# A change to a kernel

A Trainium2 kernel in raw Bass. Each change is traced through the code before it is run; then its result is given, and at the end why.

## The inputs

From the reference program:

~~~python
kernel_name = 'mk_hybrid_d1_jaxref_r8_e00b52'
~~~

The reference program's inputs, by name, type and shape:

~~~text
L0_attn_a_x: float32 [8, 512, 128]
L0_attn_a_w_qkv: float32 [3072, 128]
L0_attn_a_w_fproj: float32 [64, 32]
L0_attn_a_b_fproj: float32 [64]
L0_attn_a_w_out: float32 [128, 1024]
L0_attn_a_b_out: float32 [128]
L0_attn_b_wq: float32 [128, 128]
L0_attn_b_bq: float32 [128]
L0_attn_b_wk: float32 [128, 128]
L0_attn_b_bk: float32 [128]
L0_attn_b_wv: float32 [128, 128]
L0_attn_b_bv: float32 [128]
L0_attn_b_wo: float32 [128, 128]
L0_attn_b_bo: float32 [128]
L0_ffn_w1: float32 [512, 128]
L0_ffn_b1: float32 [512]
L0_ffn_w2: float32 [128, 512]
L0_ffn_b2: float32 [128]
~~~

## The kernel

This version passes the check below. Parts that the changes do not touch are left out, as marked.

~~~python
from contextlib import ExitStack
import numpy as np
import concourse.bass as bass
from concourse import mybir
F32 = mybir.dt.float32
F16 = mybir.dt.float16
BF16 = mybir.dt.bfloat16
ALU = mybir.AluOpType
ACT = mybir.ActivationFunctionType
AX = mybir.AxisListType
P = 128
BATCH, SEQ, DIM = 8, 512, 128
TOKENS = BATCH * SEQ
TILES = TOKENS // P
BLOCK = 512
TPB = BLOCK // P
BLOCKS = TOKENS // BLOCK
EPS = 1e-5
WSCALE = 64.0
A_HEADS, A_HEAD = 16, 64
A_INNER = A_HEADS * A_HEAD
A_PAIRS = A_HEADS // 2
# ... lines 23 to 27 left out
CHUNKS = SEQ // CHUNK
B_GROUPS = B_HEADS // 4
B_SCALE = float(B_HEAD) ** -0.5
HIDDEN = 512
HT = HIDDEN // P
def at_least(eng, sem, value):
    if not isinstance(value, int) or value > 0:
        eng.wait_ge(sem, value)
class Space:
    def __init__(self, nc, ctx, tag):
        self.nc, self.ctx, self.tag = nc, ctx, tag
    def sb(self, name, shape, dt):
        return self.ctx.enter_context(self.nc.sbuf_tensor(f"{self.tag}_{name}", shape, dt))
    def ps(self, name, shape):
        return self.ctx.enter_context(self.nc.psum_tensor(f"{self.tag}_{name}", shape, F32))
    def sem(self, name):
        return self.ctx.enter_context(self.nc.semaphore(f"{self.tag}_{name}"))
class Norm:
    def __init__(self, s, ident, minus_half, bank):
        self.ident, self.minus_half, self.bank = ident, minus_half, bank
# ... lines 48 to 53 left out
        self.normed = s.sb("normed", [P, TPB, DIM], F32)
# ... lines 55 to 59 left out
        self.turned = s.sem("turned")
        self.hi_ready = s.sem("xt_hi_ready")
        self.xt_ready = s.sem("xt_ready")
    def dve_moments(self, dve, n, x4):
        half, st = DIM // 2, self.stats
# ... lines 65 to 79 left out
    def pool_rstd(self, pool, n):
        pool.wait_ge(self.moments_ready, n + 1)
        pool.tensor_tensor(self.rstd[:], self.var_eps[:], self.minus_half[:, 0:TPB],
                           ALU.pow).then_inc(self.rstd_ready, 1)
    def dve_apply(self, dve, n, x4):
        dve.wait_ge(self.rstd_ready, n + 1)
        for t in range(TPB):
            dve.tensor_scalar(self.normed[:, t, :], x4[:, t, :], self.mean[:, t:t + 1], self.rstd[:, t:t + 1],
                              ALU.subtract, ALU.mult).then_inc(self.normed_ready, 1)
    def pe_turn(self, pe, n):
        pe.wait_ge(self.normed_ready, TPB * n + TPB)
        for t in range(TPB):
            last = pe.transpose(self.bank[:, t * P:(t + 1) * P], self.normed[:, t, :], self.ident[:])
        last.then_inc(self.turned, 1)
    def act_hi(self, act, n, hi):
        act.wait_ge(self.turned, n + 1)
        act.activation(hi, self.bank[:], ACT.Copy).then_inc(self.hi_ready, 1)
    def dve_lo(self, dve, n, hi, lo):
        dve.wait_ge(self.hi_ready, n + 1)
        dve.tensor_tensor(lo, self.bank[:], hi, ALU.subtract).then_inc(self.xt_ready, 1)
def three_products(pe, out, stat_hi, stat_lo, mov_hi, mov_lo, first=True, last=True):
    pe.matmul(out, stat_hi, mov_hi, start=first, stop=False)
# ... lines 102 to 112 stand in the diff
        self.b_four = s.sb("b_four", [P, 1], F32)
        self.b_out = s.sb("b_out", [P, DIM], F32)
        self.w1_raw = s.sb("w1_raw", [P, HT, DIM], F32)
        self.w1t_raw = s.sb("w1t_raw", [P, HIDDEN], F32)
        self.w2t_raw = s.sb("w2t_raw", [P, HT, DIM], F32)
        self.below = s.sb("below", [P, 2, HIDDEN], F16)
        self.w2_abs = s.sb("w2_abs", [P, HT, DIM], F32)
        self.mean_of_rows = s.sb("mean_of_rows", [P, P], F32)
        self.raw_b = {k: s.sb(f"w{k}_b_raw", [P, DIM], F32) for k in "kqvo"}
        self.bias_raw = s.sb("bias_raw", [2, 4, DIM], F32)
        self.bias_hi = s.sb("bias_hi", [2, 4, DIM], F16)
        self.second_row = s.sb("second_row", [2, 1], F32)
# ... lines 125 to 133 left out
        self.normed = s.sb("normed", [P, 2, TPB, DIM], F32)
        self.warm = s.sb("warm", [P, 1], F32)
        self.x_first_in = s.sem("x_first_in")
        self.x_rest_in = s.sem("x_rest_in")
        self.ident_in = s.sem("ident_in")
        self.four_in = s.sem("four_in")
# ... lines 140 to 145 stand in the diff
        self.stats_ready = s.sem("stats_ready")
        self.moment_steps = s.sem("moment_steps")
        self.moments_ready = s.sem("moments_ready")
# ... lines 149 to 151 left out
        self.turned = s.sem("turned")
        self.hi_ready = s.sem("xt_hi_ready")
        self.xt_ready = s.sem("xt_ready")
# ... lines 155 to 160 left out
        self.bias_added = s.sem("bias_added")
        self.other_hi_ready = s.sem("other_hi_ready")
        self.masks_ready = s.sem("masks_ready")
        self.alpha_summed = s.sem("alpha_summed")
        self.alpha_taken = s.sem("alpha_taken")
        self.bias_hi_ready = s.sem("bias_hi_ready")
        self.done = s.sem("done")
        self.to_split = [(t, wb[f"{k}_hi"], wb[f"{k}_lo"]) for k, t in self.raw_b.items()]
        self.LATER = 16 * (9 + len(self.raw_b))
# ... lines 170 to 178 stand in the diff
        sp.dma_start(self.w_raw[:, 0, :], d["w_a"][:, 0, :]).then_inc(self.w_first_in, 16)
        for to, name in ((self.fourier, "fourier"), (self.w_four, "w_four"), (self.b_four, "b_four")):
            sp.dma_start(to[:], d[name]).then_inc(self.four_in, 16)
# ... lines 182 to 189 stand in the diff
        for name, to in self.raw_b.items():
            sp.dma_start(to[:], d[f"w{name}_b"]).then_inc(self.later_in, 16)
        for to, name in ((self.bias_raw, "bias_b"), (self.second_row, "second_row"), (wb["own_rows"], "own_rows")):
# ... lines 193 to 199 stand in the diff
        dve.memset(self.minus_half[:], -0.5).then_inc(self.half_set, 1)
        dve.memset(self.power[:], -0.5).then_inc(self.half_set, 1)
        dve.memset(self.mean_of_rows[:], 1.0 / HIDDEN).then_inc(self.masks_ready, 1)
    def dve_stats(self, dve, blocks):
        for n in blocks:
            dve.wait_ge(self.x_first_in if n == 0 else self.x_rest_in, 16)
            for t in range(n * TPB, (n + 1) * TPB):
                dve.bn_stats(self.stats[:, t, :], self.x_all[:, t, :]).then_inc(self.stats_ready, 1)
    def dve_moments(self, dve, p):
        half, at, st = DIM // 2, self.part(p), self.stats
# ... lines 210 to 223 left out
    def pool_rstd(self, pool, p):
        at = self.part(p)
        pool.wait_ge(self.half_set, 2)
        pool.wait_ge(self.moments_ready, p + 1)
        pool.tensor_tensor(self.rstd[:, at], self.var_eps[:, at], self.power[:, at], ALU.pow).then_inc(self.rstd_ready, 1)
        pool.wait_ge(self.rstd_ready, p + 1)
        pool.tensor_tensor(self.shift[:, at], self.neg_mean[:, at], self.rstd[:, at],
                           ALU.mult).then_inc(self.shift_ready, 1)
    def dve_apply(self, dve, n):
        dve.wait_ge(self.rstd_ready, self.part_of(n) + 1)
        at_least(dve, self.turned, n - 1)
        for t in range(TPB):
# ... lines 236 to 245 stand in the diff
    def pe_turn(self, pe, n):
# ... lines 247 to 264 stand in the diff
        pool.wait_ge(self.normed_ready[n % 2], TPB * (n // 2) + TPB)
        x4 = self.x_block(n)
        pool.tensor_tensor(x4, x4, self.b_out[:].unsqueeze(1).to_broadcast([P, TPB, DIM]),
                           ALU.add).then_inc(self.bias_added, 1)
    def weights(self, n):
        return (self.w_raw[:, n, :],) + tuple(self.wa[k][:, n, :, :].rearrange("p k c -> p (k c)")
# ... lines 271 to 277 stand in the diff
    def pool_weights(self, pool, n):
        raw, hi, lo = self.weights(n)
        pool.wait_ge(self.w_hi_ready, n + 1)
        pool.wait_ge(self.w_scaled, n + 1)
        pool.tensor_tensor(lo, raw, hi, ALU.subtract).then_inc(self.w_split, 1)
    def pe_four(self, pe):
        pe.wait_ge(self.four_in, 16 * 3)
        pe.matmul(self.four_bank, self.w_four[:], self.fourier[:], start=True, stop=True).then_inc(self.four_mm, 1)
# ... lines 286 to 289 left out
    def dve_four(self, dve):
        dve.wait_ge(self.four_k_ready, 1)
        dve.tensor_scalar(self.wa["four"][:, 0, :], self.wa["four"][:, 1, :], A_SCALE, None,
                          ALU.mult).then_inc(self.four_q_ready, 1)
    def act_later(self, act):
        act.wait_ge(self.later_in, self.LATER)
        act.activation(self.bias_hi[:], self.bias_raw[:], ACT.Copy, scale=WSCALE).then_inc(self.bias_hi_ready, 1)
        for raw, hi, _ in self.to_split:
            act.activation(hi[:], raw[:], ACT.Copy, scale=WSCALE).then_inc(self.other_hi_ready, 1)
# ... lines 299 to 338 stand in the diff
    STEPS = BATCH * A_PAIRS
    UNITS = SEQ // P
    HQ = 2
    HEADCOLS = A_HEAD + 1
    with ExitStack() as ctx:
        s = Space(nc, ctx, "ah")
        cos_part = s.sb("cos_part", [P, 2, 2, SEQ], F32)
        sin_part = s.sb("sin_part", [P, 2, 2, SEQ], F32)
        rot_hi = s.sb("rot_hi", [P, 2, 2, SEQ], F16)
        rot_lo = s.sb("rot_lo", [P, 2, 2, SEQ], F16)
# ... lines 349 to 358 left out
        ot = s.sb("ot", [P, A_PAIRS, SEQ], F32)
        scores = s.ps("scores", [P, HQ, SEQ])
        turned = s.ps("turned", [P, 2, HQ, TPB, P])
# ... lines 362 to 370 stand in the diff
        partners_in = [s.sem("partners_in_q"), s.sem("partners_in_k")]
        sin_steps = [s.sem("sin_steps_q"), s.sem("sin_steps_k")]
        rotated = [s.sem("rotated_q"), s.sem("rotated_k")]
        rot_hi_ready = [s.sem("rot_hi_q"), s.sem("rot_hi_k")]
        rot_split = [s.sem("rot_split_q"), s.sem("rot_split_k")]
# ... lines 376 to 388 left out
        ot_copied = s.sem("ot_copied")
# ... lines 390 to 392 left out
        class Step:
            def __init__(self, number, residue, batch):
                self.number, self.residue, self.batch = number, residue, batch
            def ahead(self, by):
                at = self.residue + by
                return Step(self.number + by, at % A_PAIRS, self.batch + at // A_PAIRS)
            def there(self):
                return not isinstance(self.number, int) or 0 <= self.number < STEPS
            def first(self, n=1):
                return isinstance(self.number, int) and self.number < n
            def at(self, n):
                return isinstance(self.number, int) and self.number == n
            def sums(self):
                return self.number - 4
            def par(self):
                return self.residue % 2
            def tokens(self):
                return bass.ds(self.batch * SEQ, SEQ)
            def tile(self, t):
                return bass.ds(self.batch * SEQ + t * P, P)
            def pair(self):
                return slice(self.residue * P, (self.residue + 1) * P)
        MOVES = 16 * 4
        def at(n):
            return Step(n, n % A_PAIRS, n // A_PAIRS)
# ... lines 418 to 423 stand in the diff
            n, par = g.number, g.par()
            cos_of, sin_of = cos_part[:, par, which, :], sin_part[:, par, which, :]
            if n == 0:
                eng.wait_ge(prep.tables_in, 16 * 4)
            eng.wait_ge(partners_in[which], MOVES * n + MOVES)
            eng.tensor_tensor(sin_of, sin_of, sin[:, which, :], ALU.mult).then_inc(sin_steps[which], 1)
            eng.wait_ge(sin_steps[which], 2 * n + 1)
            if n == 0:
                eng.wait_ge(prep.four_k_ready, 1)
                eng.wait_ge(prep.four_q_ready, 1)
            eng.tensor_tensor(sin_of, sin_of, four[:, which, :], ALU.add).then_inc(sin_steps[which], 1)
# ... lines 435 to 440 stand in the diff
            def project(g, kind, ready):
                a = g.residue
                pe.wait_ge(prep.w_split, min(g.number, A_PAIRS - 1) + 1)
                pe.wait_ge(prep.xt_ready, g.batch + 1)
                three_products(pe, side[:], w_hi[:, a, kind, :], w_lo[:, a, kind, :], xt_hi[:, g.tokens()],
                               xt_lo[:, g.tokens()]).then_inc(ready, 1)
            def taken(which, n):
                pe.wait_ge(cos_taken[which], n + 1)
# ... lines 449 to 463 left out
            def project_v(g):
# ... lines 465 to 469 left out
                for t in range(TPB):
                    x = g.tile(t)
                    done = three_products(pe, side[:, t * P:(t + 1) * P], xt_hi[:, x], xt_lo[:, x],
                                          w_hi[:, a, V, :], w_lo[:, a, V, :])
                done.then_inc(proj_ready["v"], 1)
            def shift(g, u, own):
                n = 4 * g.number + u
                if own:
                    pe.wait_ge(shift_begun, n + 1)
# ... lines 479 to 487 stand in the diff
                half = P // 2
                for h in range(HQ):
                    r = h if own else 1 - h
                    rows = slice(r * half, (r + 1) * half)
                    done = pe.matmul(turned[:, u % 2, h, :, rows], neg_max[rows, u, h:h + 1].to_broadcast([half, P]),
# ... lines 493 to 496 left out
            def turned_score(g, u):
# ... lines 498 to 502 left out
                for i, (of_k, of_q) in enumerate(((rot_hi, rot_hi), (rot_hi, rot_lo), (rot_lo, rot_hi))):
                    for j in range(TPB):
                        for h in range(HQ):
                            rows = slice(h * A_HEAD, (h + 1) * A_HEAD)
                            done = pe.matmul(turned[:, u % 2, h, j, :], of_k[rows, par, 1, j * P:(j + 1) * P],
# ... lines 508 to 510 left out
            def score(g, u):
# ... lines 512 to 517 left out
                for h in range(HQ):
                    rows = slice(h * A_HEAD, (h + 1) * A_HEAD)
                    done = pe.matmul(scores[:, h, :], rot_hi[rows, par, 0, q], rot_hi[rows, par, 1, :], start=True,
                                     stop=True)
                done.then_inc(scores_ready, 1)
            def by_heads(g, u):
# ... lines 524 to 526 left out
                if to.there():
                    score(to, (u + 2) % 4)
                if g.there():
                    shift(g, u, True)
                    turned_score(g, u)
# ... lines 532 to 538 stand in the diff
                if u % 2 == 0:
                    at_least(pe, heads_ready, 2 * g.number + u // 2)
                for h in range(HQ):
                    to = pv[:, HQ * (u % 2) + h, :]
                    for j in range(TPB):
# ... lines 544 to 546 left out
                        done = pe.matmul(to[:, 0:HEADCOLS], p_lo, v_hi[:, par, j, h, :], start=False,
                                         stop=(j == TPB - 1))
                done.then_inc(pv_ready, 1)
            def turn_out(g):
# ... lines 551 to 555 left out
                    pe.wait_ge(x_added, g.sums() + 1)
                for t in range(TPB):
                    done = pe.transpose(side[:, t * P:(t + 1) * P], heads_out[:, g.par(), t, :], ident[:])
# ... lines 559 to 564 stand in the diff
                    tok = slice(t * P, (t + 1) * P)
                    for a in pairs:
                        done = pe.matmul(side[:, tok], ot[:, a, tok], wo[:, a, :], start=(a == pairs[0]),
                                         stop=(a == pairs[-1]))
                done.then_inc(sum_ready, 1)
            def step(g):
                last, nxt, later = g.ahead(-1), g.ahead(1), g.ahead(2)
# ... lines 572 to 581 left out
                if nxt.there():
                    project_v(nxt)
                by_heads(g, 2)
                if g.there():
                    values(g, 0)
# ... lines 587 to 614 stand in the diff
            def exps(g, u):
                n = 4 * g.number + u
                act.wait_ge(turned_ready, n + 1)
                act.activation(turned[:, u % 2, :, :, :], turned[:, u % 2, :, :, :], ACT.Exp).then_inc(exp_ready, 1)
# ... lines 619 to 649 left out
            def copy_out(g):
                act.wait_ge(proj_ready["ot"], g.number + 1)
                act.activation(ot[:, g.residue, :], side[:], ACT.Copy).then_inc(ot_copied, 1)
            def step(g):
                last, nxt, later = g.ahead(-1), g.ahead(1), g.ahead(2)
                for u, slot in enumerate(("q", "k")):
                    if nxt.there():
                        rotated_hi(nxt, u)
                    if later.there():
                        copy_full(later, u, slot)
# ... lines 660 to 665 stand in the diff
                    exps(g, 2)
                    probs_hi(g, 2)
                if last.there():
                    copy_out(last)
                if nxt.there():
# ... lines 671 to 709 stand in the diff
            def move_partners(n, which):
                sp.wait_ge(full_copied[which], n + 1)
                if n >= 2:
                    sp.wait_ge(rotated[which], n - 1)
                for h in range(HQ):
                    for half in range(2):
                        own = h * A_HEAD + half * A_HEAD // 2
                        other = h * A_HEAD + 1 - half
                        sp.dma_start(sin_part[own:own + A_HEAD // 2, n % 2, which, :],
                                     qk_full[other:(h + 1) * A_HEAD:2, which, :]).then_inc(partners_in[which], 16)
            prep.sp_loads(sp)
# ... lines 721 to 732 stand in the diff
                                   v_full[:].rearrange("p (a c) -> p a c", c=A_HEAD),
                                   v_hi[:, g.par(), :, :, 0:A_HEAD].rearrange("p t h c -> p (t h) c"),
                                   ALU.subtract).then_inc(v_split, 1)
            def step(g):
# ... lines 737 to 768 stand in the diff
            def times_cos(g, which, slot):
                n = g.number
                dve.wait_ge(proj_ready[slot], n + 1)
                if n == 0:
                    dve.wait_ge(prep.tables_in, 16 * 4)
                if not g.first(2):
                    dve.wait_ge(rot_split[which], n - 1)
                dve.tensor_tensor(cos_part[:, g.par(), which, :], side[:], cos[:, which, :],
                                  ALU.mult).then_inc(cos_taken[which], 1)
# ... lines 778 to 783 left out
            def probs_lo(g, u):
# ... lines 785 to 788 left out
                dve.tensor_tensor(pt_lo[:, u, :, :, :], turned[:, u % 2, :, :, :], pt_hi[:, u, :, :, :],
                                  ALU.subtract).then_inc(pt_split, 1)
            def normalise(g, half):
                n = 2 * g.number + half
                dve.wait_ge(pv_ready, 2 * n + 2)
                dve.reciprocal(inv_sum[:], pv[:, :, A_HEAD]).then_inc(inv_ready, 1)
                dve.wait_ge(inv_ready, n + 1)
                dve.tensor_tensor(
                    heads_out[:, g.par(), 2 * half:2 * half + 2, :].rearrange("p u (h c) -> p (u h) c", h=HQ),
# ... lines 798 to 804 stand in the diff
                x = x_all[:, of + tiles[0]:of + tiles[-1] + 1, :].rearrange("p t c -> p (t c)")
                dve.tensor_tensor(x, side[:, tiles[0] * P:(tiles[-1] + 1) * P], x, ALU.add).then_inc(x_added, 1)
            def step(g):
                last, nxt, later = g.ahead(-1), g.ahead(1), g.ahead(2)
                for u, slot in enumerate(("q", "k")):
# ... lines 810 to 819 left out
                if g.there():
                    probs_lo(g, 1)
                if nxt.there():
                    maxima(nxt, 0)
                if g.there():
# ... lines 825 to 834 stand in the diff
            dve.memset(v_hi[:], 1.0).then_inc(consts_set, 1)
            prep.dve_apply(dve, 0)
# ... lines 837 to 866 stand in the diff
        s = Space(nc, ctx, tag)
        self.x_all, self.w = x_all, w
        self.xt_hi = s.sb("xt_hi", [P, 2, BLOCK], F16)
        self.xt_lo = s.sb("xt_lo", [P, 2, BLOCK], F16)
        self.hidden = s.sb("hidden", [P, 2, HT, BLOCK], F32)
        self.up = banks[:, 0:HT, :]
        self.down = banks[:, HT + 1, :].rearrange("p (t c) -> p t c", t=TPB)
        self.norm = Norm(s, ident, minus_half, banks[:, HT, :])
        self.up_ready = s.sem("up_ready")
        self.gelu_ready = s.sem("gelu_ready")
        self.down_ready = s.sem("down_ready")
        self.bias_added = s.sem("bias_added")
        self.summed = s.sem("summed")
        self.stored = s.sem("stored")
# ... lines 881 to 887 left out
    def pe_turn(self, pe, n):
        self.norm.pe_turn(pe, n)
# ... lines 890 to 898 left out
    def pe_contract(self, pe, n):
        pe.wait_ge(self.gelu_ready, HT * n + HT)
        at_least(pe, self.summed, n)
        for t in range(TPB):
            tok = slice(t * P, (t + 1) * P)
            for j in range(HT):
                mm = pe.matmul(self.down[:, t, :], self.hidden[:, n % 2, j, tok], self.w["w2"][:, j, :],
# ... lines 906 to 913 left out
    def act_hi(self, act, n):
        self.norm.act_hi(act, n, self.xt_hi[:, n % 2, :])
# ... lines 916 to 926 left out
    def pool_rstd(self, pool, n):
        self.norm.pool_rstd(pool, n)
    def pool_bias(self, pool, n):
        pool.wait_ge(self.norm.normed_ready, TPB * n + TPB)
        x4 = self.x_block(n)
        pool.tensor_tensor(x4, x4, self.w["b2"][:].unsqueeze(1).to_broadcast([P, TPB, DIM]),
                           ALU.add).then_inc(self.bias_added, 1)
# ... lines 934 to 943 left out
    def dve_moments(self, dve, n):
        self.norm.dve_moments(dve, n, self.x_block(n))
    def dve_apply(self, dve, n):
        self.norm.dve_apply(dve, n, self.x_block(n))
    def dve_lo(self, dve, n):
        self.norm.dve_lo(dve, n, self.xt_hi[:, n % 2, :], self.xt_lo[:, n % 2, :])
# ... lines 950 to 964 left out
def after_first_attention(nc, x_all, ident, minus_half, w, wf, out):
# ... lines 966 to 968 left out
    HQ = 2
    ROWS = 32
# ... lines 971 to 973 left out
    with ExitStack() as ctx:
# ... lines 975 to 985 left out
        normed = s.sb("normed", [P, TPB, DIM], F32)
        xt_hi = s.sb("xt_hi", [P, SEQ], F16)
        xt_lo = s.sb("xt_lo", [P, SEQ], F16)
# ... lines 989 to 1028 left out
        turned = banks[:, HQ:2 * HQ, :].rearrange("p i (g k) -> p i g k", g=B_GROUPS)
        pv = banks[:, HT, :].rearrange("p (r k) -> p r k", r=4)
        back = banks[:, HT + 1, :].rearrange("p (r g e) -> p r g e", r=4, g=B_GROUPS)
        side = s.ps("side", [P, SEQ])
# ... lines 1033 to 1046 left out
        xt_ready = s.sem("xt_ready")
# ... lines 1048 to 1202 left out
            def values(b, par, u):
                c = u // 2
                if u == 0:
                    pe.wait_ge(v_columns, b + 1)
                pe.wait_ge(exp_ready, UNITS * b + u + 1)
                if u % 2 == 0:
                    at_least(pe, pv_copied, CHUNKS * b + c)
                for i, r in enumerate(unit_heads(u)):
                    for g in range(B_GROUPS):
                        mm = pe.matmul(pv[ROWS * g:ROWS * g + ROWS, r, :], v_cols[:, par, c, 4 * g + r, :],
                                       probs_t[:, u % 2, i, g, :], start=True, stop=True)
                mm.then_inc(pv_ready, 1)
# ... lines 1215 to 1604 left out
            def normalise(b, par, c):
                dve.wait_ge(back_ready, CHUNKS * b + c + 1)
                dve.reciprocal(inv_sum[:], back[:, :, :, B_HEAD].rearrange("p r g -> p g r")).then_inc(inv_ready, 1)
                dve.wait_ge(inv_ready, CHUNKS * b + c + 1)
                dve.tensor_tensor(heads_out[:, par, c, :].rearrange("p (g r e) -> p g r e", g=B_GROUPS, r=4),
                                  back[:, :, :, 0:B_HEAD].rearrange("p r g e -> p g r e"),
                                  inv_sum[:].unsqueeze(3).to_broadcast([P, B_GROUPS, 4, B_HEAD]),
                                  ALU.mult).then_inc(back_taken, 1)
# ... lines 1613 to 1722 left out
        x_all = s.sb("x_all", [P, TILES, DIM], F32)
        ident = s.sb("ident", [P, P], F32)
        minus_half = s.sb("minus_half", [P, TPB], F32)
        wf = {"sign1": s.sb("sign1", [P, HIDDEN], F16), "w2": s.sb("w2", [P, HT, DIM], F32),
              "alpha1": s.sb("alpha1", [P, HT], F32),
              "b1": s.sb("b1", [P, HT], F32), "b2": s.sb("b2", [P, DIM], F32)}
        wb = {f"{k}_{half}": s.sb(f"{k}_{half}", [P, DIM], F16) for k in "qkvo" for half in ("hi", "lo")}
        wb["bias_rows"] = s.sb("bias_rows", [P, 4, DIM], F16)
# ... lines 1731 to 1733 left out
            wa = {"xt_hi": a.sb("xt_hi", [P, TOKENS], F16), "xt_lo": a.sb("xt_lo", [P, TOKENS], F16),
                  "w_hi": a.sb("w_hi", [P, A_PAIRS, KINDS, P], F16), "w_lo": a.sb("w_lo", [P, A_PAIRS, KINDS, P], F16),
                  "wo": a.sb("wo", [P, A_PAIRS, DIM], F32),
                  "cos": a.sb("cos", [P, 2, SEQ], F32), "sin": a.sb("sin", [P, 2, SEQ], F32),
                  "four": a.sb("four", [P, 2, SEQ], F32)}
# ... lines 1739 to 1764 left out
    w1, w2 = f["ffn_w1"], f["ffn_w2"]
# ... lines 1766 to 1788 left out
~~~

## The check

Each version is built for the chip and then run in the instruction-level simulator with its race detector on. The run must end, and the outputs must be finite and agree with the reference within bounds. A version can fail by a data race, a semaphore race, a deadlock, NaN or inf, wrong values, a read of memory that it has not written, or a refusal by the build. The simulator fills memory that was never written with NaN and refuses most reads of bytes that still belong to an earlier tile.

## Change 1, to the kernel above

~~~diff
--- before.py
+++ after.py
@@ -102,11 +102,12 @@
     pe.matmul(out, stat_hi, mov_lo, start=False, stop=False)
     return pe.matmul(out, stat_lo, mov_hi, start=False, stop=last)
 class Prepare:
-    def __init__(self, nc, ctx, d, x_all, ident, minus_half, wa, wf, wb, turn_banks, four_bank, alpha_bank):
+    PARTS = ((0, 4), (4, 8), (8, 20), (20, 32))
+    def __init__(self, nc, ctx, d, x_all, ident, minus_half, wa, wf, wb, first_bank, side, four_bank):
         s = Space(nc, ctx, "p")
         self.d, self.x_all, self.ident, self.minus_half = d, x_all, ident, minus_half
         self.wa, self.wf, self.wb = wa, wf, wb
-        self.turn_banks, self.four_bank, self.alpha_bank = turn_banks, four_bank, alpha_bank
+        self.first_bank, self.side, self.four_bank = first_bank, side, four_bank
         self.w_raw = s.sb("w_raw", [P, A_PAIRS, KINDS * P], F32)
         self.fourier = s.sb("fourier", [2 * FREQS, SEQ], F32)
         self.w_four = s.sb("w_four", [2 * FREQS, P], F32)
@@ -140,6 +141,7 @@
         self.out_bias_in = s.sem("out_bias_in")
         self.tables_in = s.sem("tables_in")
         self.w_first_in = s.sem("w_first_in")
+        self.w_next_in = s.sem("w_next_in")
         self.w_rest_in = s.sem("w_rest_in")
         self.later_in = s.sem("later_in")
         self.half_set = s.sem("half_set")
@@ -170,9 +172,11 @@
     def x_block(self, n):
         return self.x_all[:, n * TPB:(n + 1) * TPB, :]
     def part_of(self, n):
-        return 0 if n == 0 else 1
+        return [first <= n * TPB < end for first, end in self.PARTS].index(True)
     def part(self, p):
-        return slice(0, TPB) if p == 0 else slice(TPB, TILES)
+        return slice(*self.PARTS[p])
+    def bank(self, n):
+        return self.first_bank if n == 0 else self.side
     def sp_loads(self, sp):
         d, wa, wf, wb = self.d, self.wa, self.wf, self.wb
         sp.dma_start(self.ident[:], d["ident"]).then_inc(self.ident_in, 16)
@@ -182,8 +186,12 @@
         for half in range(2):
             sp.dma_start(wa["cos"][:, half, :], d["cos"][half]).then_inc(self.tables_in, 16)
             sp.dma_start(wa["sin"][:, half, :], d["sin"][half]).then_inc(self.tables_in, 16)
+        sp.dma_start(self.w_raw[:, 1:4, :], d["w_a"][:, 1:4, :]).then_inc(self.w_next_in, 16)
+        sp.dma_start(self.x_all[:, TPB:TILES, :], d["x"][:, TPB:TILES, :]).then_inc(self.x_rest_in, 16)
+        sp.dma_start(self.w_raw[:, 4:A_PAIRS, :], d["w_a"][:, 4:A_PAIRS, :]).then_inc(self.w_rest_in, 16)
         sp.dma_start(self.b_out[:], d["b_out_a"]).then_inc(self.out_bias_in, 16)
-        sp.dma_start(self.w_raw[:, 1:A_PAIRS, :], d["w_a"][:, 1:A_PAIRS, :]).then_inc(self.w_rest_in, 16)
+    def sp_later(self, sp):
+        d, wa, wf, wb = self.d, self.wa, self.wf, self.wb
         for to, name in ((wa["wo"], "wo_a"), (self.w1_raw, "w1"), (self.w1t_raw, "w1t"), (self.w2t_raw, "w2t"),
                          (wf["b1"], "b1"), (wf["b2"], "b2")):
             sp.dma_start(to[:], d[name]).then_inc(self.later_in, 16)
@@ -193,7 +201,6 @@
             sp.dma_start(to[:], d[name]).then_inc(self.later_in, 16)
     def act_loads(self, act):
         act.dma_start(self.x_all[:, 0:TPB, :], self.d["x"][:, 0:TPB, :]).then_inc(self.x_first_in, 16)
-        act.dma_start(self.x_all[:, TPB:TILES, :], self.d["x"][:, TPB:TILES, :]).then_inc(self.x_rest_in, 16)
         act.wait_ge(self.half_set, 2)
         act.activation(self.warm[:], self.power[:, 0:1], ACT.Copy)
     def dve_begin(self, dve):
@@ -236,10 +243,10 @@
             c = n * TPB + t
             dve.tensor_scalar(self.normed[:, n % 2, t, :], self.x_all[:, c, :], self.mean[:, c:c + 1],
                               self.rstd[:, c:c + 1], ALU.subtract, ALU.mult).then_inc(self.normed_ready[n % 2], 1)
-    def act_apply(self, act, n):
+    def act_apply(self, act, n, tiles):
         act.wait_ge(self.shift_ready, self.part_of(n) + 1)
         at_least(act, self.turned, n - 1)
-        for t in range(TPB):
+        for t in tiles:
             c = n * TPB + t
             act.activation(self.normed[:, n % 2, t, :], self.x_all[:, c, :], ACT.Identity, bias=self.shift[:, c:c + 1],
                            scale=self.rstd[:, c:c + 1]).then_inc(self.normed_ready[n % 2], 1)
@@ -247,18 +254,17 @@
         if n == 0:
             pe.wait_ge(self.ident_in, 16)
         pe.wait_ge(self.normed_ready[n % 2], TPB * (n // 2) + TPB)
-        at_least(pe, self.xt_ready, n - 1)
         for t in range(TPB):
-            last = pe.transpose(self.turn_banks[n % 2][:, t * P:(t + 1) * P], self.normed[:, n % 2, t, :], self.ident[:])
+            last = pe.transpose(self.bank(n)[:, t * P:(t + 1) * P], self.normed[:, n % 2, t, :], self.ident[:])
         last.then_inc(self.turned, 1)
     def act_hi(self, act, n):
         act.wait_ge(self.turned, n + 1)
-        act.activation(self.wa["xt_hi"][:, n * BLOCK:(n + 1) * BLOCK], self.turn_banks[n % 2],
+        act.activation(self.wa["xt_hi"][:, n * BLOCK:(n + 1) * BLOCK], self.bank(n),
                        ACT.Copy).then_inc(self.hi_ready, 1)
     def dve_lo(self, dve, n):
         at = slice(n * BLOCK, (n + 1) * BLOCK)
         dve.wait_ge(self.hi_ready, n + 1)
-        dve.tensor_tensor(self.wa["xt_lo"][:, at], self.turn_banks[n % 2], self.wa["xt_hi"][:, at],
+        dve.tensor_tensor(self.wa["xt_lo"][:, at], self.bank(n), self.wa["xt_hi"][:, at],
                           ALU.subtract).then_inc(self.xt_ready, 1)
     def pool_bias(self, pool, n):
         pool.wait_ge(self.out_bias_in, 16)
@@ -271,7 +277,7 @@
                                               for k in ("w_hi", "w_lo"))
     def act_weights(self, act, n):
         raw, hi, _ = self.weights(n)
-        act.wait_ge(self.w_first_in if n == 0 else self.w_rest_in, 16)
+        act.wait_ge(self.w_first_in if n == 0 else self.w_next_in if n < 4 else self.w_rest_in, 16)
         act.activation(hi, raw, ACT.Copy, scale=WSCALE).then_inc(self.w_hi_ready, 1)
         act.wait_ge(self.w_hi_ready, n + 1)
         act.activation(raw, raw, ACT.Copy, scale=WSCALE).then_inc(self.w_scaled, 1)
@@ -299,40 +305,49 @@
     def pe_alpha(self, pe):
         pe.wait_ge(self.masks_ready, 2)
         for j in range(HT):
-            mm = pe.matmul(self.alpha_bank[:, 0:DIM], self.mean_of_rows[:], self.w2_abs[:, j, :], start=(j == 0),
+            mm = pe.matmul(self.side[:, 0:DIM], self.mean_of_rows[:], self.w2_abs[:, j, :], start=(j == 0),
                            stop=(j == HT - 1))
         mm.then_inc(self.alpha_summed, 1)
-    def dve_later(self, dve):
+    def dve_later(self, dve, piece):
         wf, wb = self.wf, self.wb
-        dve.wait_ge(self.later_in, self.LATER)
-        dve.scalar_tensor_tensor(out=self.w2_abs[:], in0=self.w2t_raw[:], scalar=-1.0, in1=self.w2t_raw[:], op0=ALU.mult,
-                                 op1=ALU.max).then_inc(self.masks_ready, 1)
         w2_flat = self.w2t_raw[:].rearrange("p a c -> p (a c)")
-        s2_flat = wf["w2"][:].rearrange("p a c -> p (a c)")
-        dve.tensor_scalar(self.below[:, 0, :], self.w1t_raw[:], 0.0, None, ALU.is_lt).then_inc(self.masks_ready, 1)
-        dve.tensor_scalar(self.below[:, 1, :], w2_flat, 0.0, None, ALU.is_lt).then_inc(self.masks_ready, 1)
-        dve.tensor_reduce(wf["alpha1"][:], self.w1_raw[:], AX.X, ALU.add,
-                          apply_absolute_value=True).then_inc(self.masks_ready, 1)
-        dve.wait_ge(self.masks_ready, 4)
-        dve.scalar_tensor_tensor(out=wf["sign1"][:], in0=self.w1t_raw[:], scalar=0.0, in1=self.below[:, 0, :],
-                                 op0=ALU.is_gt, op1=ALU.subtract).then_inc(self.done, 1)
-        dve.scalar_tensor_tensor(out=s2_flat, in0=w2_flat, scalar=0.0, in1=self.below[:, 1, :],
-                                 op0=ALU.is_gt, op1=ALU.subtract).then_inc(self.masks_ready, 1)
-        dve.wait_ge(self.masks_ready, 5)
-        dve.wait_ge(self.bias_hi_ready, 1)
-        dve.tensor_scalar(wf["alpha1"][:], wf["alpha1"][:], 1.0 / DIM, None, ALU.mult).then_inc(self.done, 1)
-        dve.tensor_scalar(self.bias_raw[:], self.bias_raw[:], WSCALE, None, ALU.mult).then_inc(self.masks_ready, 1)
-        dve.memset(wb["bias_rows"][:], 0.0).then_inc(self.masks_ready, 1)
-        dve.wait_ge(self.masks_ready, 8)
-        dve.scalar_tensor_tensor(out=wb["bias_rows"][0:2, :, :], in0=self.bias_hi[:], scalar=self.second_row[:, 0:1],
-                                 in1=self.bias_raw[:], op0=ALU.mult, op1=ALU.add).then_inc(self.done, 1)
-        for n, (raw, hi, lo) in enumerate(self.to_split):
-            dve.wait_ge(self.other_hi_ready, n + 1)
-            dve.scalar_tensor_tensor(out=lo[:], in0=raw[:], scalar=WSCALE, in1=hi[:], op0=ALU.mult,
-                                     op1=ALU.subtract).then_inc(self.done, 1)
+        if piece == 0:
+            dve.wait_ge(self.later_in, self.LATER)
+            dve.scalar_tensor_tensor(out=self.w2_abs[:], in0=self.w2t_raw[:], scalar=-1.0, in1=self.w2t_raw[:],
+                                     op0=ALU.mult, op1=ALU.max).then_inc(self.masks_ready, 1)
+        if piece == 1:
+            dve.tensor_scalar(self.below[:, 0, :], self.w1t_raw[:], 0.0, None, ALU.is_lt).then_inc(self.masks_ready, 1)
+            dve.tensor_scalar(self.below[:, 1, :], w2_flat, 0.0, None, ALU.is_lt).then_inc(self.masks_ready, 1)
+        if piece == 2:
+            dve.tensor_reduce(wf["alpha1"][:], self.w1_raw[:], AX.X, ALU.add,
+                              apply_absolute_value=True).then_inc(self.masks_ready, 1)
+        if piece == 3:
+            dve.wait_ge(self.masks_ready, 4)
+            dve.scalar_tensor_tensor(out=wf["sign1"][:], in0=self.w1t_raw[:], scalar=0.0, in1=self.below[:, 0, :],
+                                     op0=ALU.is_gt, op1=ALU.subtract)
+        if piece == 4:
+            dve.scalar_tensor_tensor(out=wf["w2"][:].rearrange("p a c -> p (a c)"), in0=w2_flat, scalar=0.0,
+                                     in1=self.below[:, 1, :], op0=ALU.is_gt, op1=ALU.subtract).then_inc(self.masks_ready, 1)
+        if piece == 5:
+            dve.wait_ge(self.masks_ready, 5)
+            dve.wait_ge(self.bias_hi_ready, 1)
+            dve.tensor_scalar(wf["alpha1"][:], wf["alpha1"][:], 1.0 / DIM, None, ALU.mult)
+            dve.tensor_scalar(self.bias_raw[:], self.bias_raw[:], WSCALE, None, ALU.mult).then_inc(self.masks_ready, 1)
+            dve.memset(wb["bias_rows"][:], 0.0).then_inc(self.masks_ready, 1)
+        if piece == 6:
+            dve.wait_ge(self.masks_ready, 8)
+            dve.scalar_tensor_tensor(out=wb["bias_rows"][0:2, :, :], in0=self.bias_hi[:], scalar=self.second_row[:, 0:1],
+                                     in1=self.bias_raw[:], op0=ALU.mult, op1=ALU.add)
+        if 6 <= piece < 6 + len(self.to_split):
+            raw, hi, lo = self.to_split[piece - 6]
+            dve.wait_ge(self.other_hi_ready, piece - 5)
+            dve.scalar_tensor_tensor(out=lo[:], in0=raw[:], scalar=WSCALE, in1=hi[:], op0=ALU.mult, op1=ALU.subtract)
+    def dve_alpha(self, dve):
+        w2 = self.wf["w2"]
         dve.wait_ge(self.alpha_summed, 1)
         dve.wait_ge(self.masks_ready, 6)
-        dve.tensor_tensor(wf["w2"][:], self.alpha_bank[:, 0:DIM].unsqueeze(1).to_broadcast([P, HT, DIM]), wf["w2"][:], ALU.mult).then_inc(self.alpha_taken, 1)
+        dve.tensor_tensor(w2[:], self.side[:, 0:DIM].unsqueeze(1).to_broadcast([P, HT, DIM]), w2[:],
+                          ALU.mult).then_inc(self.alpha_taken, 1)
 def first_attention(nc, d, x_all, ident, minus_half, wa, wf, wb):
     xt_hi, xt_lo, w_hi, w_lo, wo, cos, sin, four = (
         wa[k] for k in ("xt_hi", "xt_lo", "w_hi", "w_lo", "wo", "cos", "sin", "four"))
@@ -362,9 +377,7 @@
         pv = s.ps("pv", [P, 2 * HQ, P])
         side = s.ps("side", [P, SEQ])
         prep = Prepare(nc, ctx, d, x_all, ident, minus_half, wa, wf, wb,
-                       [pv[:].rearrange("p a b -> p (a b)"), turned[:, 1, 1, :, :].rearrange("p a b -> p (a b)")],
-                       turned[:, 0, 0, :, :].rearrange("p a b -> p (a b)"),
-                       turned[:, 1, 0, :, :].rearrange("p a b -> p (a b)"))
+                       pv[:].rearrange("p a b -> p (a b)"), side[:], turned[:, 0, 0, :, :].rearrange("p a b -> p (a b)"))
         proj_ready = {k: s.sem(f"proj_ready_{k}") for k in ("q", "k", "v", "ot")}
         cos_taken = [s.sem("cos_taken_q"), s.sem("cos_taken_k")]
         full_copied = [s.sem("full_copied_q"), s.sem("full_copied_k")]
@@ -418,6 +431,10 @@
         def run(eng, step):
             for n in range(STEPS + 1):
                 step(at(n))
+        def next_block(g):
+            return g.batch + 1 if g.residue == 4 and g.batch + 1 < BLOCKS else None
+        def scales_second_layer(g):
+            return g.residue == 4 and g.batch + 1 == BLOCKS
         def output_tiles(g):
             return range(TPB) if g.at(STEPS) else [g.residue % 4]
         def rotate(eng, which, g):
@@ -435,6 +452,10 @@
             eng.wait_ge(sin_steps[which], 2 * n + 2)
             eng.wait_ge(cos_taken[which], n + 1)
             eng.tensor_tensor(cos_of, cos_of, sin_of, ALU.add).then_inc(rotated[which], 1)
+        def rotated_lo(eng, g, which):
+            eng.wait_ge(rot_hi_ready[which], g.number + 1)
+            eng.tensor_tensor(rot_lo[:, g.par(), which, :], cos_part[:, g.par(), which, :],
+                              rot_hi[:, g.par(), which, :], ALU.subtract).then_inc(rot_split[which], 1)
         block = ctx.enter_context(nc.Block())
         @block.tensor
         def _(pe):
@@ -479,9 +500,6 @@
                 else:
                     if n == 0:
                         pe.wait_ge(prep.four_k_ready, 1)
-                    if n == 1:
-                        pe.wait_ge(prep.xt_ready, BLOCKS)
-                        pe.wait_ge(prep.alpha_taken, 1)
                     pe.wait_ge(max_ready, n + 1)
                     if not (g.first() and u < 2):
                         pe.wait_ge(pt_split, n - 1)
@@ -532,7 +550,7 @@
             def values(g, u):
                 par = g.par()
                 if g.at(0) and u == 0:
-                    pe.wait_ge(prep.xt_ready, BLOCKS)
+                    pe.wait_ge(prep.xt_ready, 1)
                 if u == 0:
                     pe.wait_ge(v_split, g.number + 1)
                 pe.wait_ge(pt_split, 4 * g.number + u + 1)
@@ -559,6 +577,10 @@
                 done.then_inc(proj_ready["ot"], 1)
             def project_out(g):
                 pe.wait_ge(ot_copied, g.number)
+                if next_block(g) is not None:
+                    pe.wait_ge(prep.xt_ready, next_block(g) + 1)
+                if scales_second_layer(g):
+                    pe.wait_ge(prep.alpha_taken, 1)
                 first = g.ahead(-4 - g.residue % 4).residue
                 pairs = range(first, first + 4)
                 for t in output_tiles(g):
@@ -587,28 +609,28 @@
                 if last.there():
                     turn_out(last)
                 by_heads(g, 3)
+                if next_block(g) is not None:
+                    pe.wait_ge(ot_copied, g.number)
+                    prep.pe_turn(pe, next_block(g))
+                if scales_second_layer(g):
+                    pe.wait_ge(ot_copied, g.number)
+                    prep.pe_alpha(pe)
+                if g.residue == 4 and g.there():
+                    values(g, 1)
                 if not g.first(4):
                     project_out(g)
-                if g.there():
+                if g.residue != 4 and g.there():
                     values(g, 1)
             prep.pe_turn(pe, 0)
             prep.pe_four(pe)
             query(at(0))
             key(at(0))
-            prep.pe_turn(pe, 1)
-            prep.pe_turn(pe, 2)
             query(at(1))
             key(at(1))
-            prep.pe_turn(pe, 3)
             project_v(at(0))
-            prep.pe_turn(pe, 4)
-            prep.pe_turn(pe, 5)
             pe.wait_ge(consts_set, 2)
             score(at(0), 0)
-            prep.pe_turn(pe, 6)
-            prep.pe_turn(pe, 7)
             score(at(0), 1)
-            prep.pe_alpha(pe)
             run(pe, step)
         @block.scalar
         def _(act):
@@ -660,6 +682,8 @@
                     if g.there():
                         exps(g, u)
                         probs_hi(g, u)
+                if 4 <= g.number + 4 < A_PAIRS:
+                    prep.act_weights(act, g.number + 4)
                 if nxt.there():
                     value_full(nxt)
                 if g.there():
@@ -671,39 +695,30 @@
                     value_hi(nxt)
                 if g.there():
                     exps(g, 3)
+                    if next_block(g) is not None:
+                        prep.act_hi(act, next_block(g))
                     probs_hi(g, 3)
+                if g.residue in (2, 3) and g.batch + 1 < BLOCKS:
+                    half = 2 * (g.residue - 2)
+                    prep.act_apply(act, g.batch + 1, range(half, half + 2))
+                if g.at(9):
+                    prep.act_later(act)
             prep.act_loads(act)
+            prep.act_weights(act, 0)
             prep.act_hi(act, 0)
-            prep.act_weights(act, 0)
             prep.act_four(act)
             copy_full(at(0), 0, "q")
             prep.act_weights(act, 1)
             copy_full(at(0), 1, "k")
             prep.act_weights(act, 2)
-            prep.act_apply(act, 1)
-            prep.act_hi(act, 1)
-            prep.act_weights(act, 3)
             rotated_hi(at(0), 0)
-            prep.act_hi(act, 2)
             copy_full(at(1), 0, "q")
             rotated_hi(at(0), 1)
-            prep.act_apply(act, 3)
             copy_full(at(1), 1, "k")
-            prep.act_hi(act, 3)
             act.wait_ge(consts_set, 2)
             value_full(at(0))
             value_hi(at(0))
-            prep.act_weights(act, 4)
-            prep.act_hi(act, 4)
-            prep.act_apply(act, 5)
-            prep.act_weights(act, 5)
-            prep.act_hi(act, 5)
-            prep.act_weights(act, 6)
-            prep.act_hi(act, 6)
-            prep.act_apply(act, 7)
-            prep.act_weights(act, 7)
-            prep.act_hi(act, 7)
-            prep.act_later(act)
+            prep.act_weights(act, 3)
             run(act, step)
         @block.sync
         def _(sp):
@@ -721,12 +736,10 @@
             for n in range(STEPS):
                 for which in range(2):
                     move_partners(n, which)
+                if n == 1:
+                    prep.sp_later(sp)
         @block.gpsimd
         def _(pool):
-            def rotated_lo(g, which):
-                pool.wait_ge(rot_hi_ready[which], g.number + 1)
-                pool.tensor_tensor(rot_lo[:, g.par(), which, :], cos_part[:, g.par(), which, :],
-                                   rot_hi[:, g.par(), which, :], ALU.subtract).then_inc(rot_split[which], 1)
             def value_lo(g):
                 pool.wait_ge(v_hi_ready, g.number + 1)
                 pool.tensor_tensor(v_lo[:, g.par(), :, :, :].rearrange("p t h c -> p (t h) c"),
@@ -737,32 +750,33 @@
                 nxt, later = g.ahead(1), g.ahead(2)
                 for which in range(2):
                     if nxt.there():
-                        rotated_lo(nxt, which)
+                        rotated_lo(pool, nxt, which)
+                if g.at(2):
+                    prep.pool_rstd(pool, 1)
+                if g.at(10):
+                    prep.pool_rstd(pool, 2)
+                if g.at(34):
+                    prep.pool_rstd(pool, 3)
                 for which in range(2):
                     if later.there():
                         rotate(pool, which, later)
+                if 4 <= g.number + 4 < A_PAIRS:
+                    prep.pool_weights(pool, g.number + 4)
                 if nxt.there():
                     value_lo(nxt)
+                if g.at(2):
+                    prep.pool_bias(pool, 0)
+                if g.residue == 5 and g.batch + 1 < BLOCKS:
+                    prep.pool_bias(pool, g.batch + 1)
             prep.pool_rstd(pool, 0)
             prep.pool_weights(pool, 0)
-            prep.pool_bias(pool, 0)
             prep.pool_weights(pool, 1)
-            rotate(pool, 0, at(0))
-            prep.pool_rstd(pool, 1)
+            rotated_lo(pool, at(0), 0)
             prep.pool_weights(pool, 2)
-            prep.pool_bias(pool, 1)
-            rotated_lo(at(0), 0)
-            prep.pool_bias(pool, 2)
-            rotated_lo(at(0), 1)
+            rotate(pool, 0, at(1))
+            value_lo(at(0))
+            rotate(pool, 1, at(1))
             prep.pool_weights(pool, 3)
-            rotate(pool, 0, at(1))
-            prep.pool_bias(pool, 3)
-            value_lo(at(0))
-            prep.pool_weights(pool, 4)
-            for n in range(4, BLOCKS):
-                prep.pool_bias(pool, n)
-                if n > 4:
-                    prep.pool_weights(pool, n)
             run(pool, step)
         @block.vector
         def _(dve):
@@ -798,7 +812,7 @@
                     pv[:, :, 0:A_HEAD], inv_sum[:].unsqueeze(2).to_broadcast([P, 2 * HQ, A_HEAD]),
                     ALU.mult).then_inc(heads_ready, 1)
             def add_out(g):
-                dve.wait_ge(prep.bias_added, BLOCKS)
+                dve.wait_ge(prep.bias_added, g.ahead(-4).batch + 1)
                 dve.wait_ge(sum_ready, g.sums() + 1)
                 tiles = output_tiles(g)
                 of = g.ahead(-4).batch * TPB
@@ -825,10 +839,30 @@
                     probs_lo(g, 2)
                 if nxt.there():
                     maxima(nxt, 1)
+                if next_block(g) is not None:
+                    prep.dve_lo(dve, next_block(g))
+                if scales_second_layer(g):
+                    prep.dve_alpha(dve)
+                if g.residue == 4 and g.there():
+                    normalise(g, 0)
                 if not g.first(4):
                     add_out(g)
-                if g.there():
+                if g.residue != 4 and g.there():
                     normalise(g, 0)
+                if g.at(0):
+                    prep.dve_stats(dve, [1])
+                if g.at(1):
+                    prep.dve_moments(dve, 1)
+                if 2 <= g.number < 5:
+                    prep.dve_stats(dve, [g.number])
+                if g.at(9):
+                    prep.dve_moments(dve, 2)
+                if 10 <= g.number < 20:
+                    prep.dve_later(dve, g.number - 10)
+                if 29 <= g.number < 32:
+                    prep.dve_stats(dve, [g.number - 24])
+                if g.at(33):
+                    prep.dve_moments(dve, 3)
             prep.dve_begin(dve)
             prep.dve_stats(dve, [0])
             prep.dve_moments(dve, 0)
@@ -837,30 +871,16 @@
             dve.wait_ge(prep.ident_in, 16)
             dve.tensor_copy(unit[:], ident[:]).then_inc(consts_set, 1)
             prep.dve_lo(dve, 0)
-            prep.dve_stats(dve, [1])
             times_cos(at(0), 0, "q")
             prep.dve_four(dve)
-            prep.dve_stats(dve, [2, 3])
             times_cos(at(0), 1, "k")
-            prep.dve_stats(dve, [4, 5, 6, 7])
-            prep.dve_moments(dve, 1)
+            rotate(dve, 0, at(0))
+            times_cos(at(1), 0, "q")
             rotate(dve, 1, at(0))
-            prep.dve_apply(dve, 2)
-            prep.dve_lo(dve, 1)
-            prep.dve_lo(dve, 2)
-            times_cos(at(1), 0, "q")
-            prep.dve_apply(dve, 4)
             times_cos(at(1), 1, "k")
-            prep.dve_lo(dve, 3)
-            rotate(dve, 1, at(1))
-            prep.dve_lo(dve, 4)
-            prep.dve_apply(dve, 6)
-            prep.dve_lo(dve, 5)
+            rotated_lo(dve, at(0), 1)
             maxima(at(0), 0)
-            prep.dve_lo(dve, 6)
-            prep.dve_lo(dve, 7)
             maxima(at(0), 1)
-            prep.dve_later(dve)
             run(dve, step)
 class FeedForward:
     def __init__(self, nc, ctx, x_all, ident, minus_half, w, tag, banks):
~~~

### Trace

Step 1. Hunks in order.
- `Prepare`: four `PARTS`; turns use `first_bank` (pv) for block 0 and `side` afterwards; alpha also goes to `side`.
- New semaphore `w_next_in`; `part_of`, `part` and `bank` follow.
- Loads: the x rest moves from ACT to SP, `w_raw` is split 1:4 and 4:8, and the thirteen `later_in` loads, `wa["wo"]` among them, move into `sp_later`.
- `act_apply` takes tiles; `pe_turn` loses its `xt_ready` wait.
- `dve_later` is cut into ten pieces with its `done` increments gone; `dve_alpha` is separate.
- `next_block`, `scales_second_layer` and a shared `rotated_lo` are new.
- PE: `shift` loses `xt_ready, BLOCKS` and `alpha_taken`; `values` waits for `xt_ready, 1`; `project_out` gets two conditional waits; turns and alpha move into steps.
- ACT, SP, Pool and DVE preludes shrink and their work moves into numbered steps. Rotations of step 0 go to DVE.

Step 2. Parts. Tile ranges are 0-4, 4-8, 8-20, 20-32. `part_of(1)`=1, blocks 2, 3 and 4 give 2, and blocks 5, 6 and 7 give 3. DVE takes stats of block 1 at step 0 and moments 1 at step 1; Pool `pool_rstd(1)` is at 2, `act_apply(1)` at 2 and 3. Stats 2, 3, 4 come at steps 2-4, moments 2 at 9, rstd at 10, apply of block 2 at 10. Stats 5-7 come at 29-31, moments 3 at 33, rstd at 34, apply of block 5 at 34. Each producer stands in an earlier or the same step. The inner waits of `dve_moments` are left out and are not guessed at.

Step 3. Can `side` be overwritten while in use at residue 4? At g=4 `turn_out(3)` fills it, ACT's `copy_out` increments `ot_copied` to 4, and PE waits `ot_copied, 4` before `prep.pe_turn(pe, 1)`. ACT reads it in `act_hi`, DVE in `dve_lo`, which raises `xt_ready` to 2. `project_out` waits `xt_ready, next_block(g) + 1` = 2 before writing. At g=60 alpha uses the same bank and `alpha_taken, 1` guards the next writer. Both uses of the bank are ordered.

Step 4. Does the new order at residue 4 lock up? PE runs `by_heads(g, 3)`, turn, `values(g, 1)`, `project_out`. ACT runs `exps(g, 3)` then `act_hi`; DVE runs `dve_lo`, `normalise(g, 0)`, `add_out`. `normalise` needs `pv_ready` 4g+2, given by `values(g, 1)` before `project_out`, and `add_out` needs the sum afterwards. The two orders match, so no cycle.

Step 5. Normed slots: `pe_turn(1)` wants `normed_ready[1]` 4, from two tiles at residue 2 and two at residue 3. Block 2 wants `normed_ready[0]` 8: 4 from DVE and 4 from ACT. Block 3 reuses slot 1 after `turned` reaches 2. Block 7 wants 16 and gets 4·4. Those counts agree.

Step 6. `rotated` and `sin_steps` are now raised by DVE for n=0 and by Pool for n=1. Can Pool's increment meet DVE's wait? For which=0, Pool first runs `rotated_lo(pool, at(0), 0)`, which waits on `rot_hi_ready[0]`, raised by ACT after `rotated[0]` from DVE. For which=1, Pool first runs `value_lo(at(0))`; ACT's `value_hi(at(0))` follows `rotated_hi(at(0), 1)`, which needs DVE's rotation. `rot_split[1]`: Pool's second increment follows ACT `rotated_hi(at(1), 1)`, behind `exps(at(0), 0)`, behind `max_ready` from DVE's `maxima(at(0), 0)`, issued after `rotated_lo(dve, at(0), 1)`. All three are separated.

Step 7. Preludes. DVE's `rotate(dve, 0, at(0))` needs partners from `copy_full(at(0), 0)`, early on ACT. `times_cos(at(1), 0)` needs PE's `query(at(1))` and `w_split` 2, from Pool's second weights. ACT issues weights 0-3 in the prelude and 4-7 in steps 0-3; `query(at(4))` comes at step 2, after weights 4 of step 0. Block 1 of xt is ready in step 4, used from step 6. No stall appears.

Step 8. Bias: `pool_bias(0)` at step 2 precedes `add_out(4)`, which wants 1. At g=12 it wants 2, given at step 5. At g=64 it wants 8, given at step 53.

Step 9. `dve_later`: masks go 1 (mean_of_rows), 2 after piece 0, 4 after piece 1, 5 after piece 2, 6 after piece 4, 8 after piece 5. Waits 4, 5, 8 are met. Pieces 6-9 wait for `other_hi_ready` 1-4, filled by `act_later` at step 9. No printed line waits for `done`.

Step 10. Removed waits. `shift` with n=1 used to wait `alpha_taken, 1`. That value followed `alpha_summed`, which followed `masks_ready, 2`, which followed DVE's `dve.wait_ge(self.later_in, self.LATER)`. LATER is 16·13=208, and the first of the thirteen loads writes `wa["wo"]`. So PE once had all those loads behind it before its first `project_out`. What replaces this for `wo`?

Step 11. `project_out` starts at g=4: `pe.matmul(side[:, tok], ot[:, a, tok], wo[:, a, :], ...)` with pairs 0-3. Its waits are `ot_copied, 4` and `xt_ready, 2`. `alpha_taken` is waited for only at g=60. `later_in` is waited for by `act_later` at step 9 and DVE piece 0 at step 10, both later than PE's read in step 4. `xt_ready` 2 descends from x loads, stats, Pool rstd and ACT apply, none of which touches `later_in`. `ot_copied` descends from values and projection, again without it.

Step 12. Could SP's queue order help? `sp_later` is issued after `move_partners(1, ...)`, and the partners of n=2 and later, on other semaphores, are issued behind it. The Trainium skill's page "DMA: Bandwidth & Descriptors" says that completion is not FIFO per issuing engine, and that the full count on a DMA's own semaphore is what shows its data landed. `partners_in` therefore proves nothing about `wo`. Lines 551-555 and 572-581 are left out; they could hold a wait, but no printed line does.

Step 13. The DMA write of `wo` and PE's reads at steps 4 to 9 are unordered. The load may well have landed by then, giving right numbers, but a race detector judges the missing edge. Banks, counts and the shared semaphores otherwise hold up, and no deadlock was found. The forecast is a data race on `wo`, with some doubt left for the hidden lines and for how queue order is modelled.

Verdict before the run: it fails with a data race (chance of passing: 27 in 100).

### Result

The version passed the check. It also gave the right result on a Trainium2 chip.

## Why change 1 passed

A near version deadlocked:

~~~text
DeadlockException: Deadlock detected!
simulate(): machine quiescent with 11 timeline(s) still parked — deadlock:
  Core 0: DVE waits for PE, PE waits for DVE.
  Core 0: DVE is stuck at I-23095 (TensorReduce, kernel.py:800): ah_scores_ready (Sem155) is 3 and must be >= 4. PE I-164 (Matmult, kernel.py:541) would add 1, but comes 4 instructions after I-159, where PE is stuck; 252 more instructions would add to it.
  Core 0: PE is stuck at I-159 (EventSemaphore, just before kernel.py:513): p_xt_ready (Sem120) is 1 and must be >= 8. DVE I-23285 (TensorTensor, kernel.py:267) would add 1, but comes 122 instructions after I-23095, where DVE is stuck; 6 more instructions would add to it.
[cut]
~~~

From that version to this one:

~~~diff
--- before.py
+++ after.py
@@ -501,7 +501,4 @@
                     if n == 0:
                         pe.wait_ge(prep.four_k_ready, 1)
-                    if n == 1:
-                        pe.wait_ge(prep.xt_ready, BLOCKS)
-                        pe.wait_ge(prep.alpha_taken, 1)
                     pe.wait_ge(max_ready, n + 1)
                     if not (g.first() and u < 2):
@@ -554,5 +551,5 @@
                 par = g.par()
                 if g.at(0) and u == 0:
-                    pe.wait_ge(prep.xt_ready, BLOCKS)
+                    pe.wait_ge(prep.xt_ready, 1)
                 if u == 0:
                     pe.wait_ge(v_split, g.number + 1)
~~~

The easiest places to break are the PSUM banks and the waits that kept attention off them. The rule comes from the code: a wait may ask only for increments that can be issued before it.

`dve_lo` for blocks 1 to 7 now runs inside `step`, at residue 4. The near version still waited `pe.wait_ge(prep.xt_ready, BLOCKS)` in `shift` at n == 1. Its message shows PE stuck with `p_xt_ready` at 1 and needing 8. DVE, which holds the other seven increments, is stuck on `ah_scores_ready` at 3, needing 4 from a PE matmul behind that wait. The `BLOCKS` wait in `values` would also have blocked (not run alone).

Removing the waits is sound because the banks moved. Only block 0 uses pv, and `pe.wait_ge(prep.xt_ready, 1)` guards it. Later turns and alpha use `side`, entered after `pe.wait_ge(ot_copied, g.number)`. It is left through `pe.wait_ge(prep.xt_ready, next_block(g) + 1)` or `pe.wait_ge(prep.alpha_taken, 1)` before `project_out` writes.

For `wo` no printed wait names `later_in` before step 4. Likely its order comes through later `partners_in` transfers on the same SP queue, which the checker appears to accept. The DMA skill page does not grant that order. The chip run was right, which shows a correct result there, not a guarantee.

The trace in hindsight. Step 13's forecast went wrong, on the ground laid in step 12; step 11's list of the printed waits is true. Step 12 said "`partners_in` therefore proves nothing about `wo`", and step 13 turned this into a race report. The skill page does deny FIFO completion, but how the checker orders DMAs of one queue was assumed.

The printed code offers the path. `prep.sp_later(sp)` comes after `move_partners(1, ...)` and before `move_partners(2, ...)`; rotation, scores and values of step 2 depend on the latter, and `project_out` first reads `wo` at step 4. If the checker takes queue order as completion order, that chain is closed. This explanation is likely, not shown by a message.

Steps 3, 4 and 7 were right about `side`, the residue 4 order and the absence of a stall. Step 10 discussed the removed `alpha_taken` wait but not the removed `xt_ready, BLOCKS`, and no step tied either to the old turn and alpha banks inside `turned`, nor the `values` wait to pv. The recounted figures (208, the `normed_ready` totals, the masks, the bias counts) agree.

To carry over. When preparation work moves from a prelude into the main steps, recount every wait for its final total against the increments that can still be issued before it, and check which bank each removed wait protected. Report a DMA ordered only by its queue as unproven on the chip, apart from the forecast of what the checker flags.
